# A change to a kernel

A Trainium2 kernel in raw Bass. Each change is traced through the code before it is run; then its result is given, and at the end why.

## The inputs

The reference program's inputs, by name, type and shape:

~~~text
x: float32 [128, 64, 1024]
cond_128: float32 [128, 128]
fside_S_0: float32 [64]
L0_cond_W0: float32 [128, 128]
L0_cond_b0: float32 [128]
L0_cond_W1: float32 [128, 128]
L0_cond_b1: float32 [128]
L0_cond_W2: float32 [128, 8]
L0_cond_b2: float32 [8]
L0_cond_weight: float32 [8, 64, 64, 1]
L0_cond_bias_k: float32 [8, 64]
L0_attn_w_qkv: float32 [1536, 1024]
L0_attn_b_qkv: float32 [1536]
L0_attn_w_o: float32 [1024, 512]
L0_attn_b_o: float32 [1024]
L0_cond2_weight: float32 [64, 16, 9]
L0_cond2_c_weight: float32 [64, 128]
L0_ffn_kernel: bool [1024, 1024]
L0_ffn_scale: float32 []
~~~

## The kernel

This version passes the check below. Parts that the changes do not touch are left out, as marked.

~~~python
from contextlib import ExitStack
import numpy as np
import concourse.bass as bass
from concourse import mybir
F32 = mybir.dt.float32
F32R = mybir.dt.float32r
BF16 = mybir.dt.bfloat16
U8 = mybir.dt.uint8
ALU = mybir.AluOpType
ACT = mybir.ActivationFunctionType
AX = mybir.AxisListType
# ... lines 12 to 17 stand in the diff
HP = HEADS // 2
QKV = 3 * PART
EXPERTS = 8
TAPS, PAD = 9, 4
GROUPS = 4
GC = SEQ // GROUPS
PH = P // GC
NJ = HID // PH
# ... lines 26 to 36 stand in the diff
    with eng.Fori(loop_from // 2, loop_to // 2) as r:
        step(r, 0)
        step(r, 1)
    for s in range(loop_to, last + 1):
        step(s // 2, s % 2)
def build(nc, x, cond, fside, w0, b0, w1, b1, w2, b2, experts, bias_k,
          w_qkv, b_qkv, w_o, b_o, conv_w, ctx_w, ffn_k, ffn_scale, out):
# ... lines 44 to 51 left out
    with ExitStack() as whole:
        def sb(name, shape, dt=F32):
            return whole.enter_context(nc.sbuf_tensor(name, shape, dt))
        ident = sb("ident", [P, P])
        with ExitStack() as setup:
            setup_tiles = setup_tensors(nc, setup)
        late = Late()
        late.wo_rows = sb("wo_rows", [P, PH, PART])
        late.kernel_u8 = sb("kernel_u8", [P, PH, HID], U8)
        late.conv_rows = sb("conv_rows", [SEQ, GC, TAPS])
# ... lines 62 to 68 stand in the diff
        late.wo_hi = sb("wo_hi", [P, HP, HID], F32R)
        late.wo_lo = sb("wo_lo", [P, HP, HID], F32R)
        late.bands = sb("bands", [P, 2, GROUPS, P])
        late.vals = sb("vals_in", [P, 2, HP, P])
        late.x_sb = sb("x_res", [P, 2, HID])
        attend(nc, x_rows, cond, fside, w0, b0, w1, b1, w2, b2, experts, bias_k, ctx_w, w_qkv, b_qkv,
               w_o, b_o, conv_w, ffn_k, ffn_scale, ident, setup_tiles, late, w_hi, w_lo, exp_d, mix_d, aggb_d, convb_d, vals_d)
        feed_forward(nc, x_rows, ident, late, convb_d, vals_d, x1_d, out_rows)
class Late:
    pass
class Setup:
    pass
# ... lines 81 to 87 stand in the diff
KS = PARTS * PARTS * EXPERTS
OG = P // EXPERTS
MIXES = SEQ * SEQ // BANK
def setup_tensors(nc, stack):
    def sb(name, shape, dt=F32):
        return stack.enter_context(nc.sbuf_tensor(name, shape, dt))
# ... lines 94 to 129 left out
def attend(nc, x_rows, cond, fside, w0, b0, w1, b1, w2, b2, experts, bias_k, ctx_w, w_qkv, b_qkv,
           w_o, b_o, conv_w, ffn_k, ffn_scale, ident, st, late, w_hi, w_lo, exp_d, mix_d, aggb_d, convb_d, vals_d):
    with ExitStack() as ctx:
        def sb(name, shape, dt=F32):
            return ctx.enter_context(nc.sbuf_tensor(name, shape, dt))
        def bank(name):
            return ctx.enter_context(nc.psum_tensor(name, [P, BANK], F32))
        def sem(name):
            return ctx.enter_context(nc.semaphore(name))
# ... lines 139 to 154 stand in the diff
        row_sum = sb("row_sum", [P, HEADS])
        row_inv = sb("row_inv", [P, HEADS])
        probs = sb("probs", [P, HEADS, P])
        probs_t = sb("probs_t", [P, HEADS, P])
        vals = sb("vals", [P, 2, HP, P])
# ... lines 160 to 178 stand in the diff
        rows_in = [sem(f"rows_in{n}") for n in range(WB)]
        zeroed, consts, masks = sem("zeroed"), sem("consts"), sem("masks")
        chain_pe, chain_act, chain_dve = sem("chain_pe"), sem("chain_act"), sem("chain_dve")
        mix_acc, mix_out = sem("mix_acc"), [sem("mix_out0"), sem("mix_out1")]
        mix_stored = [sem(f"mix_stored{n}") for n in range(MIX_SLOTS)]
        biases_stored, late_in = sem("biases_stored"), sem("late_in")
        attn_first = sem("attn_first")
# ... lines 186 to 197 stand in the diff
            gate(0)
            for f in range(FT):
# ... lines 200 to 205 left out
        def wt_out(w, n):
            f, half = n // 2, n % 2
            return w[:, 4 * half:4 * half + 4, f * P:(f + 1) * P]
        with nc.Block() as block:
# ... lines 210 to 216 stand in the diff
                        sp.dma_start(late.x_sb[:, n, :], x_rows[n]).then_inc(attn_first, 16)
                def load_tile(f):
# ... lines 219 to 221 left out
                def load_small(*loads):
                    for dst, src, done in loads:
                        sp.dma_start(dst, src).then_inc(done, 16)
# ... lines 225 to 228 left out
                def load_late():
                    sp.wait_ge(wt_acc, 2 * FT)
                    for dst, src in ((late.wo_rows[:, :, :], w_o.rearrange("(j p) n -> j p n", p=PH)),
# ... lines 232 to 235 left out
                        sp.dma_start(dst, src).then_inc(late_in, 16)
                def load_x(t, r, c):
                    if live(t - 2):
                        sp.wait_ge(y_added, 2 * (t - 1))
                    sp.dma_start(x_sb[:, c, :], x_rows[t]).then_inc(inputs_in[c], 16)
                def load_mix(t, r, c):
                    for b in range(2):
                        half = slice(SEQ * b, SEQ * b + SEQ)
                        sp.dma_start(mix_sb[half, c, half], mix_pairs[t, half, :]).then_inc(inputs_in[c], 16)
                    sp.dma_start(aggb_sb[:, c, :], aggb_d[t].to_broadcast([P, P])).then_inc(inputs_in[c], 16)
                def store(t, r, c):
# ... lines 247 to 262 stand in the diff
                           (st.w0[:, :], w0, w0_in),
                           (st.b0[:, :], b0.rearrange("(p a) -> p a", a=1), w0_in))
                load_tile(0)
                load_small((st.w1[:, :], w1, w1_in),
                           (st.b1[:, :], b1.rearrange("(p a) -> p a", a=1), w1_in),
                           (st.w2[:, :], w2, w2_in),
                           (st.b2[:, :], b2.rearrange("(a k) -> a k", a=1).to_broadcast([BATCH, EXPERTS]), w2_in))
# ... lines 270 to 283 left out
                for n in range(0, MIXES, 2):
                    store_mixed(n)
                    store_mixed(n + 1)
                    if n == 2:
# ... lines 288 to 290 left out
                        load_x(0, 0, 0)
                    if n < 4:
                        load_tile(8 + n // 2)
                sp.wait_ge(cleared, 3)
                sp.wait_ge(biases_stored, 32)
# ... lines 296 to 305 stand in the diff
                for c in range(2):
                    sp.wait_ge(vals_stored[c], 16 * (PAIRS // 2))
            @block.gpsimd
            def _(pool):
                nc.gpsimd.memset(ident[:, :], 0.0).then_inc(zeroed, 1)
                nc.gpsimd.memset(st.tri[:, :], 1.0).then_inc(zeroed, 1)
                pool.wait_ge(zeroed, 2)
                nc.gpsimd.affine_select(out=ident[:, :], in_=ident[:, :], compare_op=ALU.not_equal, fill=1.0,
# ... lines 314 to 319 left out
                def add_masked(t, r, c):
                    pool.wait_ge(scores_cut, t + 1)
# ... lines 322 to 338 stand in the diff
            def _(act):
                def gate(k):
                    if k == 1:
                        act.wait_ge(chain_pe, 2)
                        nc.scalar.activation(st.h1[:, :], qkv_ps[1][:, 0:BATCH], ACT.Gelu,
                                             bias=st.b0[:, 0:1]).then_inc(chain_act, 1)
                    if k == 2:
                        act.wait_ge(chain_pe, 3)
                        nc.scalar.activation(st.h2[:, :], qkv_ps[0][:, 0:BATCH], ACT.Gelu,
# ... lines 348 to 352 left out
                    if mixes_at(k) is not None:
# ... lines 354 to 357 left out
                        nc.scalar.activation(st.mix[:, n % MIX_SLOTS, :], mix_ps[0][:, :], ACT.Copy).then_inc(mix_out[0], 1)
                def tile_high(f):
                    for n in (2 * f, 2 * f + 1):
                        act.wait_ge(wt_acc, n + 1)
                        nc.scalar.activation(wt_out(w_hi, n), wt_ps[n % 4][:, :].rearrange("p (q f) -> p q f", q=4),
                                             ACT.Copy).then_inc(wt_hi, 1)
                def values_out(t, r, c):
# ... lines 365 to 391 stand in the diff
                    for b in range(2):
                        act.wait_ge(probs_turned, 2 * t + b + 1)
                        nc.scalar.activation(probs_t[:, 4 * b:4 * b + 4, :],
                                             y_ps[b][:, :].rearrange("p (a n) -> p a n", a=4),
                                             ACT.Copy).then_inc(probs_t_out, 1)
                def wo_high_part(*phases):
# ... lines 398 to 428 stand in the diff
                dve.wait_ge(consts, 2)
                for b in range(2):
                    rows = slice(SEQ * b, SEQ * b + SEQ)
                    last = nc.vector.tensor_copy(mask[rows, :], st.tri[rows, rows])
                last.then_inc(masks, 1)
                dve.wait_ge(masks, 1)
                nc.vector.tensor_scalar(masked[:, :], mask[:, :], -MASKED, MASKED, ALU.mult, ALU.add).then_inc(masks, 1)
                def gate(k):
                    if k == 0:
                        dve.wait_ge(chain_pe, 1)
                        nc.vector.tensor_copy(st.cond_t[:, :], qkv_ps[0][:, 0:BATCH]).then_inc(chain_dve, 1)
# ... lines 440 to 477 left out
                    if k == 4:
                        dve.wait_ge(chain_pe, 5)
                        nc.vector.tensor_copy(st.att_parts_t[:, :], qkv_ps[0][0:KS, 0:BATCH]).then_inc(chain_dve, 1)
                        nc.vector.tensor_copy(st.att_t[:, :], qkv_ps[0][0:EXPERTS, P:P + BATCH]).then_inc(chain_dve, 1)
                        nc.vector.tensor_copy(st.ctxw_t[:, :], qkv_ps[0][:, 2 * P:2 * P + SEQ]).then_inc(chain_dve, 1)
                    if k == 6:
                        dve.wait_ge(chain_pe, 7)
                        nc.vector.tensor_copy(st.aggb[:, :], qkv_ps[1][:, 0:SEQ]).then_inc(chain_dve, 1)
                        nc.vector.tensor_tensor(st.convb[:, :], qkv_ps[0][:, 0:SEQ], st.fside[:, :],
                                                ALU.add).then_inc(chain_dve, 1)
# ... lines 488 to 493 left out
                def tile_low(f):
                    for n in (2 * f, 2 * f + 1):
# ... lines 496 to 543 stand in the diff
                    nc.vector.reciprocal(row_inv[:, :], row_sum[:, :]).then_inc(inverted, 1)
                def normalise(t, r, c):
                    dve.wait_ge(inverted, t + 1)
                    if live(t - 1):
                        dve.wait_ge(probs_turned, 2 * t)
                    for b in range(2):
                        half = slice(SEQ * b, SEQ * b + SEQ)
                        for parity in range(2):
                            heads = slice(HP * parity, HP * parity + HP)
                            last = nc.vector.tensor_tensor(
                                probs[half, :, half].rearrange("p (a e) f -> p e a f", e=2)[:, parity],
                                exps[half, heads, :],
                                row_inv[half, heads].unsqueeze(2).to_broadcast([SEQ, HP, SEQ]), ALU.mult)
                    last.then_inc(probs_ready, 1)
                def add_bias(t, r, c):
                    for b in range(2):
                        chunks = slice(4 * b, 4 * b + 4)
                        dve.wait_ge(y_acc, 2 * t + b + 1)
                        if live(t - 1):
                            dve.wait_ge(y_low, 2 * t + b - 1)
                        nc.vector.tensor_tensor(y_sum[:, chunks, :], y_ps[b][:, :].rearrange("p (a n) -> p a n", a=4),
# ... lines 565 to 582 stand in the diff
                dve.wait_ge(pad_zero, 1)
# ... lines 584 to 590 stand in the diff
                    if k == 0:
                        pe.wait_ge(cond_in, 16)
                        pe.transpose(qkv_ps[0][:, 0:BATCH], st.cond[:, :], ident[:, :]).then_inc(chain_pe, 1)
                    if k == 1:
                        pe.wait_ge(w0_in, 32)
                        pe.wait_ge(chain_dve, 1)
                        pe.matmul(qkv_ps[1][:, 0:BATCH], st.w0[:, :], st.cond_t[:, :], start=True, stop=True).then_inc(chain_pe, 1)
                    if k == 2:
                        pe.wait_ge(w1_in, 32)
                        pe.wait_ge(chain_act, 1)
                        pe.matmul(qkv_ps[0][:, 0:BATCH], st.w1[:, :], st.h1[:, :], start=True, stop=True).then_inc(chain_pe, 1)
                    if k == 3:
                        pe.wait_ge(w2_in, 32)
                        pe.wait_ge(chain_act, 2)
                        pe.matmul(qkv_ps[1][:, 0:EXPERTS], st.h2[:, :], st.w2[:, :], start=True, stop=True).then_inc(chain_pe, 1)
# ... lines 606 to 626 left out
                def turn_tile(f):
                    pe.wait_ge(rows_in[f % WB], 16 * (f // WB + 1))
                    for n in (2 * f, 2 * f + 1):
                        if n >= 4:
                            pe.wait_ge(wt_lo, n - 3)
                        for q in range(4):
                            h = 4 * (n % 2) + q
                            last = pe.transpose(wt_ps[n % 4][:, q * P:(q + 1) * P],
                                                w_rows[f % WB][:, h * P:(h + 1) * P], ident[:, :])
                        last.then_inc(wt_acc, 1)
                def mix_x(t, r, c):
                    if isinstance(t, int) and t == 0:
# ... lines 639 to 703 stand in the diff
                def turn_wo(*phases):
# ... lines 705 to 750 stand in the diff
        def sb(name, shape, dt=F32):
            return ctx.enter_context(nc.sbuf_tensor(name, shape, dt))
        def bank(name):
            return ctx.enter_context(nc.psum_tensor(name, [P, BANK], F32))
# ... lines 755 to 760 stand in the diff
        conv_ps = [bank("conv_ps0"), bank("conv_ps1")]
# ... lines 762 to 771 stand in the diff
        attn_in = [sem("attn_in0"), sem("attn_in1")]
        convb_in = [sem("convb_in0"), sem("convb_in1")]
        x1_stored = [sem("x1_stored0"), sem("x1_stored1")]
        win_in = [sem("win_in0"), sem("win_in1")]
        x1_in = [sem("x1_in0"), sem("x1_in1")]
        out_stored = [sem("out_stored0"), sem("out_stored1")]
        edges, signed = sem("edges"), sem("signed")
        vals_high, vals_low = sem("vals_high"), sem("vals_low")
        x_biased = sem("x_biased")
        out_acc, x1_ready = sem("out_acc"), sem("x1_ready")
        conv_acc, conv_added, conv_high, conv_low = sem("conv_acc"), sem("conv_added"), sem("conv_high"), sem("conv_low")
        ffn_acc, result_ready = sem("ffn_acc"), sem("result_ready")
        FIRST, LOOP, ENDS, LAST = -3, 2, PAIRS - 4, PAIRS - 1
        H4 = PH // 2
        with nc.Block() as block:
            @block.sync
            def _(sp):
# ... lines 789 to 830 left out
            def _(pool):
# ... lines 832 to 850 left out
            def _(act):
# ... lines 852 to 870 left out
            def _(dve):
# ... lines 872 to 897 left out
                def finish(t, r, c):
# ... lines 899 to 901 left out
                    for b in range(2):
                        cols = slice(b * BANK, (b + 1) * BANK)
# ... lines 904 to 920 left out
            def _(pe):
                def project(t, r, c):
                    pe.wait_ge(vals_low, t + 1)
                    for b in range(2):
# ... lines 925 to 927 left out
                        for a in range(HP):
                            for v, w in ((vals_hi, wo_hi), (vals_hi, wo_lo), (vals_lo, wo_hi)):
                                last = pe.matmul(out_ps[b][:, :], v[:, c, a, :], w[:, a, b * BANK:(b + 1) * BANK],
# ... lines 931 to 933 left out
                def convolve(t, r, c):
                    pe.wait_ge(win_in[c], 16 * PH * (r + 1))
                    for g in range(BG):
                        if g % 4 == 0 and live(t - 1):
                            pe.wait_ge(conv_added, 2 * t + g // 4 - 1)
                        for d in range(2):
                            last = pe.matmul(conv_ps[g // 4][:, (g % 4) * P:(g % 4 + 1) * P],
# ... lines 941 to 944 left out
                def feed(t, r, c):
# ... lines 946 to 948 left out
                    for b in range(2):
# ... lines 950 to 952 left out
                        for p in range(PH):
                            for m in (conv_hi, conv_lo):
                                last = pe.matmul(ffn_ps[b][:, :], m[:, c, p].rearrange("p g o -> p (g o)"), signs[:, p, b * BANK:(b + 1) * BANK],
# ... lines 956 to 986 left out
~~~

## The check

Each version is built for the chip and then run in the instruction-level simulator with its race detector on. The run must end, and the outputs must be finite and agree with the reference within bounds. A version can fail by a data race, a semaphore race, a deadlock, NaN or inf, wrong values, a read of memory that it has not written, or a refusal by the build. The simulator fills memory that was never written with NaN and refuses most reads of bytes that still belong to an earlier tile.

## Change 1, to the kernel above

~~~diff
--- before.py
+++ after.py
@@ -12,6 +12,7 @@
 P = 128
 BATCH, SEQ, HID = 128, 64, 1024
 PAIRS = BATCH // 2
+QUADS = PAIRS // 2
 HC = HID // P
 HEADS, HEAD = 8, 64
 PART = HEADS * HEAD
@@ -26,11 +27,13 @@
 BG = 2 * GROUPS
 BANK = 512
 MASKED = -10000.0
-def live(t):
-    return not isinstance(t, int) or 0 <= t < PAIRS
+def live(t, steps=PAIRS):
+    return not isinstance(t, int) or 0 <= t < steps
 def at(r, c, d):
     r2, c2 = r + (c + d) // 2, (c + d) % 2
     return 2 * r2 + c2, r2, c2
+def pair(q, e):
+    return 2 * q + e, q, e
 def run_steps(eng, step, first, loop_from, loop_to, last):
     for s in range(first, loop_from):
         step(s // 2, s % 2)
@@ -62,7 +65,7 @@
         late.bo = sb("bo_sb", [P, HID])
         late.scale = sb("scale_sb", [P, 1])
         late.conv_pad = sb("conv_pad", [SEQ, CK, GC])
-        late.x1_res = sb("x1_res", [P, 2, PH, NJ])
+        late.conv = sb("conv", [P, PH, BG, GC])
         with ExitStack() as weights:
             w_hi = weights.enter_context(nc.sbuf_tensor("w_hi", [P, HC, QKV], F32R))
             w_lo = weights.enter_context(nc.sbuf_tensor("w_lo", [P, HC, QKV], F32R))
@@ -81,7 +84,7 @@
 CK = 24
 FT = QKV // P
 WB = 7
-OWN = 2
+OWN = 1
 MIX_SLOTS = 4
 EARLY = 9
 PARTS = 3
@@ -139,16 +142,16 @@
         sb("weights_rest", [P, 2 * HC * QKV - (2 * HP * HID + 2 * GROUPS * P + 2 * HP * P + 2 * HID)])
         mask = sb("mask", [P, SEQ])
         masked = sb("masked", [P, SEQ])
-        bias_sb = sb("bias_sb", [P, QKV])
+        qk_bias = sb("qk_bias", [P, 2 * HP])
+        v_bias = sb("v_bias", [P, PART])
         x_sb = sb("x_sb", [P, 2, HID])
         mix_sb = sb("mix_sb", [P, 2, P])
         aggb_sb = sb("aggb_sb", [P, 2, P])
         y_sum = sb("y_sum", [P, HC, P])
-        y_hi = sb("y_hi", [P, 2, HC, P], F32R)
-        y_lo = sb("y_lo", [P, 2, HC, P], F32R)
-        qk = sb("qk", [P, 2, PART])
+        y_hi = sb("y_hi", [P, 2, HC, 2 * P], F32R)
+        y_lo = sb("y_lo", [P, 2, HC, 2 * P], F32R)
         v_sb = sb("v_sb", [P, 2, PART])
-        qk_t = sb("qk_t", [P, 2, HP, P])
+        qk_t = sb("qk_t", [P, 2 * HP, 2 * P])
         scores = sb("scores", [P, HEADS, SEQ])
         row_max = sb("row_max", [P, HEADS])
         exps = sb("exps", [P, HEADS, SEQ])
@@ -160,19 +163,18 @@
         qkv_ps = [bank("qkv_ps0"), bank("qkv_ps1")]
         y_ps = [bank("y_ps0"), bank("y_ps1")]
         score_ps = [bank("score_ps0"), bank("score_ps1")]
-        turn_ps = [bank("turn_ps0"), bank("turn_ps1")]
+        vals_ps = [bank("vals_ps0"), bank("vals_ps1")]
         inputs_in = [sem("inputs_in0"), sem("inputs_in1")]
         bias_in, cleared = sem("bias_in"), sem("cleared")
         y_acc, y_added, y_high, y_low = sem("y_acc"), sem("y_added"), sem("y_high"), sem("y_low")
         qkv_acc, qkv_out = sem("qkv_acc"), sem("qkv_out")
-        turned, qk_t_out = sem("turned"), sem("qk_t_out")
         scores_acc, scores_cut, scores_masked = sem("scores_acc"), sem("scores_cut"), sem("scores_masked")
         maxed, shifted, exped, summed, inverted = (sem("maxed"), sem("shifted"), sem("exped"), sem("summed"),
                                                    sem("inverted"))
         probs_ready, probs_turned, probs_t_out = sem("probs_ready"), sem("probs_turned"), sem("probs_t_out")
         vals_acc, vals_out = sem("vals_acc"), sem("vals_out")
         vals_stored = [sem("vals_stored0"), sem("vals_stored1")]
-        FIRST, LOOP, ENDS, LAST = -1, 4, PAIRS - 2, PAIRS + 1
+        FIRST, LOOP, ENDS, LAST = -1, 2, QUADS - 2, QUADS
         cond_in, w0_in, w1_in, w2_in, biases_in, experts_in = (sem("cond_in"), sem("w0_in"), sem("w1_in"), sem("w2_in"),
                                                                sem("biases_in"), sem("experts_in"))
         experts_split, parts_stored, parts_in = sem("experts_split"), sem("parts_stored"), sem("parts_in")
@@ -186,12 +188,13 @@
         wo_turned, wo_high, wo_low = sem("wo_turned"), sem("wo_high"), sem("wo_low")
         pad_zero, padded = sem("pad_zero"), sem("padded")
         bands_turned, bands_out = sem("bands_turned"), sem("bands_out")
-        wo_ps = [qkv_ps[0], qkv_ps[1], turn_ps[1]]
+        wo_ps = qkv_ps
         wt_acc, wt_hi, wt_lo = sem("wt_acc"), sem("wt_hi"), sem("wt_lo")
-        wt_ps = [score_ps[0], score_ps[1], turn_ps[0], turn_ps[1]]
+        wt_ps = score_ps + vals_ps
         mix_ps = [y_ps[0], y_ps[1]]
         w_rows = [st.w_rows[:, n, :] for n in range(OWN)] + [
-            probs_t[:, :, :].rearrange("p a n -> p (a n)"), qk[:, :, :].rearrange("p a n -> p (a n)"),
+            probs_t[:, :, :].rearrange("p a n -> p (a n)"), qk_t[:, 0:HP, :].rearrange("p a n -> p (a n)"),
+            qk_t[:, HP:2 * HP, :].rearrange("p a n -> p (a n)"),
             v_sb[:, :, :].rearrange("p a n -> p (a n)"), vals[:, :, :, :].rearrange("p s a n -> p (s a n)"),
             y_sum[:, :, :].rearrange("p a n -> p (a n)")]
         def run_setup(gate, tile, step):
@@ -210,7 +213,7 @@
             @block.sync
             def _(sp):
                 def load_first_attention():
-                    sp.wait_ge(qkv_acc, 3 * PAIRS)
+                    sp.wait_ge(qkv_acc, 6 * QUADS)
                     for n in range(2):
                         sp.wait_ge(vals_stored[n], 16)
                         sp.dma_start(late.vals[:, n, :, :].rearrange("p a n -> p (a n)"), vals_d[n]).then_inc(attn_first, 16)
@@ -247,16 +250,17 @@
                     sp.wait_ge(vals_out, t + 1)
                     sp.dma_start(vals_d[t], vals[:, c, :, :].rearrange("p a n -> p (a n)")).then_inc(vals_stored[c], 16)
                 def step(r, c):
-                    if live(at(r, c, 2)[0]):
-                        if not isinstance(r, int) or at(r, c, 0)[0] >= 0:
-                            load_x(*at(r, c, 2))
-                        load_mix(*at(r, c, 2))
-                    if live(at(r, c, -2)[0]):
-                        store(*at(r, c, -2))
-                    if isinstance(r, int) and at(r, c, 0)[0] == 1:
+                    q = at(r, c, 0)[0]
+                    for e in range(2):
+                        if live(q + 2, QUADS):
+                            load_x(*pair(q + 2, e))
+                            load_mix(*pair(q + 2, e))
+                        if live(q - 1, QUADS):
+                            store(*pair(q - 1, e))
+                        if isinstance(q, int) and q == QUADS and e == 0:
+                            load_first_attention()
+                    if isinstance(q, int) and q == 0:
                         load_late()
-                    if isinstance(r, int) and at(r, c, 0)[0] == PAIRS:
-                        load_first_attention()
                 mix_pairs = mix_d.rearrange("(t b) i o -> t (b i) o", b=2)
                 load_small((st.cond[:, :], cond, cond_in),
                            (st.experts[:, :], experts.rearrange("k (g o) i a -> (k g) (o i a)", g=OG), experts_in),
@@ -296,10 +300,13 @@
                 for n in range(MIX_SLOTS):
                     sp.wait_ge(mix_stored[n], 16 * (MIXES // MIX_SLOTS))
                 load_mix(0, 0, 0)
+                load_x(1, 0, 1)
                 load_tile(10)
                 load_tile(11)
-                load_x(1, 0, 1)
-                sp.dma_start(bias_sb[:, :], b_qkv.rearrange("(a n) -> a n", a=1).to_broadcast([P, QKV])).then_inc(bias_in, 16)
+                load_mix(1, 0, 1)
+                load_small(*[(qk_bias[:, n:n + 1], b_qkv[n * P:(n + 1) * P].rearrange("(p a) -> p a", a=1), bias_in)
+                             for n in range(2 * HP)],
+                           (v_bias[:, :], b_qkv[2 * PART:].rearrange("(a n) -> a n", a=1).to_broadcast([P, PART]), bias_in))
                 run_steps(sp, step, FIRST, LOOP, ENDS, LAST)
                 sp.wait_ge(late_in, 80)
                 sp.wait_ge(attn_first, 64)
@@ -322,17 +329,20 @@
                     nc.gpsimd.tensor_tensor(scores[:, :, :], scores[:, :, :],
                                             masked[:, :].unsqueeze(1).to_broadcast([P, HEADS, SEQ]),
                                             ALU.add).then_inc(scores_masked, 1)
-                def low_part(t, r, c):
+                def low_part(t, r, c, slot):
                     for b in range(2):
                         chunks = slice(4 * b, 4 * b + 4)
                         pool.wait_ge(y_high, 2 * t + b + 1)
-                        nc.gpsimd.tensor_tensor(y_lo[:, c, chunks, :], y_sum[:, chunks, :],
-                                                y_hi[:, c, chunks, :].bitcast(F32), ALU.subtract).then_inc(y_low, 1)
+                        nc.gpsimd.tensor_tensor(y_lo[:, slot, chunks, c * P:(c + 1) * P], y_sum[:, chunks, :],
+                                                y_hi[:, slot, chunks, c * P:(c + 1) * P].bitcast(F32),
+                                                ALU.subtract).then_inc(y_low, 1)
                 def step(r, c):
-                    if live(at(r, c, -1)[0]):
-                        add_masked(*at(r, c, -1))
-                    if live(at(r, c, 1)[0]):
-                        low_part(*at(r, c, 1))
+                    q = at(r, c, 0)[0]
+                    for e in range(2):
+                        if live(q - 1, QUADS):
+                            add_masked(*pair(q - 1, e))
+                        if live(q + 1, QUADS):
+                            low_part(*pair(q + 1, e), at(r, c, 1)[2])
                 run_steps(pool, step, FIRST, LOOP, ENDS, LAST)
                 nc.gpsimd.memset(late.conv_pad[:, :, :], 0.0).then_inc(pad_zero, 1)
             @block.scalar
@@ -365,27 +375,20 @@
                     act.wait_ge(vals_acc, t + 1)
                     if live(t - 2):
                         act.wait_ge(vals_stored[c], 16 * r)
-                    nc.scalar.activation(vals[:, c, :, :], turn_ps[0][:, :].rearrange("p (a n) -> p a n", a=HP),
+                    nc.scalar.activation(vals[:, c, :, :], vals_ps[c][:, :].rearrange("p (a n) -> p a n", a=HP),
                                          ACT.Copy).then_inc(vals_out, 1)
                 def exponent(t, r, c):
                     act.wait_ge(shifted, t + 1)
                     if live(t - 1):
                         act.wait_ge(probs_ready, t)
                     nc.scalar.activation(exps[:, :, :], scores[:, :, :], ACT.Exp).then_inc(exped, 1)
-                def high_part(t, r, c):
-                    if live(t - 2):
-                        act.wait_ge(qkv_acc, 3 * (t - 1))
+                def high_part(t, r, c, slot):
+                    if live(r - 2, QUADS):
+                        act.wait_ge(qkv_acc, 6 * (r - 1))
                     for b in range(2):
                         chunks = slice(4 * b, 4 * b + 4)
                         act.wait_ge(y_added, 2 * t + b + 1)
-                        nc.scalar.activation(y_hi[:, c, chunks, :], y_sum[:, chunks, :], ACT.Copy).then_inc(y_high, 1)
-                def qk_turned_out(t, r, c):
-                    if live(t - 1):
-                        act.wait_ge(scores_acc, t)
-                    for j in range(2):
-                        act.wait_ge(turned, 2 * t + j + 1)
-                        nc.scalar.activation(qk_t[:, j, :, :], turn_ps[j][:, :].rearrange("p (a n) -> p a n", a=HP),
-                                             ACT.Copy).then_inc(qk_t_out, 1)
+                        nc.scalar.activation(y_hi[:, slot, chunks, c * P:(c + 1) * P], y_sum[:, chunks, :], ACT.Copy).then_inc(y_high, 1)
                 def probs_turned_out(t, r, c):
                     if live(t - 1):
                         act.wait_ge(vals_acc, t)
@@ -398,31 +401,38 @@
                     for n in phases:
                         act.wait_ge(wo_turned, n + 1)
                         nc.scalar.activation(late.wo_hi[:, :, n * P:(n + 1) * P],
-                                             wo_ps[n % 3][:, :].rearrange("p (a n) -> p a n", a=HP),
+                                             wo_ps[n % 2][:, :].rearrange("p (a n) -> p a n", a=HP),
                                              ACT.Copy).then_inc(wo_high, 1)
                 def step(r, c):
-                    if live(at(r, c, -2)[0]):
-                        values_out(*at(r, c, -2))
-                    ending = isinstance(r, int) and at(r, c, 0)[0] == PAIRS
+                    q = at(r, c, 0)[0]
+                    ending = isinstance(q, int) and q == QUADS
                     if ending:
-                        wo_high_part(0, 1, 2, 3)
-                    if live(at(r, c, -1)[0]):
-                        exponent(*at(r, c, -1))
+                        wo_high_part(0, 1)
+                    if live(q - 1, QUADS):
+                        exponent(*pair(q - 1, 0))
                     if ending:
-                        wo_high_part(4)
-                    if live(at(r, c, 1)[0]):
-                        high_part(*at(r, c, 1))
-                    if live(at(r, c, 0)[0]):
-                        qk_turned_out(*at(r, c, 0))
-                    if live(at(r, c, -1)[0]):
-                        probs_turned_out(*at(r, c, -1))
+                        wo_high_part(2, 3)
+                    if live(q + 1, QUADS):
+                        high_part(*pair(q + 1, 0), at(r, c, 1)[2])
+                    if live(q - 1, QUADS):
+                        probs_turned_out(*pair(q - 1, 0))
+                        exponent(*pair(q - 1, 1))
+                        values_out(*pair(q - 1, 0))
+                    if ending:
+                        wo_high_part(4, 5)
+                    if live(q + 1, QUADS):
+                        high_part(*pair(q + 1, 1), at(r, c, 1)[2])
+                    if live(q - 1, QUADS):
+                        probs_turned_out(*pair(q - 1, 1))
+                        values_out(*pair(q - 1, 1))
+                    if ending:
+                        wo_high_part(6, 7)
                 run_setup(gate, tile_high, step)
                 run_steps(act, step, 0, LOOP, ENDS, LAST)
-                wo_high_part(5, 6, 7)
                 for d in range(2):
                     act.wait_ge(bands_turned, d + 1)
                     nc.scalar.activation(late.bands[:, d, :, :].rearrange("p g (q o) -> p q g o", q=PH),
-                                         wo_ps[(PH + d) % 3][:, :].rearrange("p (q g o) -> p q g o", q=PH, g=GROUPS),
+                                         wo_ps[(PH + d) % 2][:, :].rearrange("p (q g o) -> p q g o", q=PH, g=GROUPS),
                                          ACT.Copy).then_inc(bands_out, 1)
             @block.vector
             def _(dve):
@@ -496,48 +506,47 @@
                         dve.wait_ge(wt_hi, n + 1)
                         nc.vector.tensor_tensor(wt_out(w_lo, n), wt_ps[n % 4][:, :].rearrange("p (q f) -> p q f", q=4),
                                                 wt_out(w_hi, n).bitcast(F32), ALU.subtract).then_inc(wt_lo, 1)
-                def qkv_part_out(t, r, c, j):
-                    if isinstance(t, int) and t == 0 and j == 0:
-                        dve.wait_ge(bias_in, 16)
-                    dve.wait_ge(qkv_acc, 3 * t + j + 1)
-                    if j < 2:
-                        if live(t - 1):
-                            dve.wait_ge(turned, 2 * t + j - 1)
-                        dst = qk[:, j, :]
-                    else:
-                        if live(t - 2):
-                            dve.wait_ge(vals_acc, t - 1)
-                        dst = v_sb[:, c, :]
-                    nc.vector.tensor_tensor(dst, qkv_ps[(c + j) % 2][:, :], bias_sb[:, j * PART:(j + 1) * PART],
+                def qk_part_out(q, i):
+                    if isinstance(q, int) and q == 0 and i == 0:
+                        dve.wait_ge(bias_in, 16 * (2 * HP + 1))
+                    dve.wait_ge(qkv_acc, 6 * q + i + 1)
+                    if live(q - 1, QUADS):
+                        dve.wait_ge(scores_acc, 2 * q)
+                    nc.vector.tensor_tensor(qk_t[:, 2 * i:2 * i + 2, :],
+                                            qkv_ps[i % 2][:, :].rearrange("p (a n) -> p a n", a=2),
+                                            qk_bias[:, 2 * i:2 * i + 2].unsqueeze(2).to_broadcast([P, 2, 2 * P]),
                                             ALU.add).then_inc(qkv_out, 1)
+                def v_out(t, q, e):
+                    dve.wait_ge(qkv_acc, 6 * q + 4 + e + 1)
+                    if live(t - 2):
+                        dve.wait_ge(vals_acc, t - 1)
+                    nc.vector.tensor_tensor(v_sb[:, e, :], qkv_ps[e][:, :], v_bias[:, :], ALU.add).then_inc(qkv_out, 1)
                 def wo_low_part(*phases):
                     for n in phases:
                         dve.wait_ge(wo_high, n + 1)
                         nc.vector.tensor_tensor(late.wo_lo[:, :, n * P:(n + 1) * P],
-                                                wo_ps[n % 3][:, :].rearrange("p (a n) -> p a n", a=HP),
+                                                wo_ps[n % 2][:, :].rearrange("p (a n) -> p a n", a=HP),
                                                 late.wo_hi[:, :, n * P:(n + 1) * P].bitcast(F32),
                                                 ALU.subtract).then_inc(wo_low, 1)
                 def softmax(t, r, c):
-                    ending = isinstance(t, int) and t == PAIRS - 1
-                    dve.wait_ge(scores_acc, t + 1)
+                    ending = isinstance(t, int) and t >= PAIRS - 2
+                    dve.wait_ge(scores_acc, 2 * (r + 1))
                     if live(t - 1):
                         dve.wait_ge(exped, t)
                     for parity in range(2):
                         last = nc.vector.tensor_tensor(
                             scores[:, HP * parity:HP * parity + HP, :],
-                            score_ps[parity][:, 0:HP * SEQ].rearrange("p (a f) -> p a f", a=HP),
+                            score_ps[parity][:, c * HP * SEQ:(c + 1) * HP * SEQ].rearrange("p (a f) -> p a f", a=HP),
                             mask[:, :].unsqueeze(1).to_broadcast([P, HP, SEQ]), ALU.mult)
                     last.then_inc(scores_cut, 1)
                     if ending:
-                        wo_low_part(0, 1)
+                        wo_low_part(2 * c, 2 * c + 1)
                     dve.wait_ge(scores_masked, t + 1)
                     nc.vector.tensor_reduce(row_max[:, :], scores[:, :, :], AX.X, ALU.max).then_inc(maxed, 1)
                     dve.wait_ge(maxed, t + 1)
                     nc.vector.tensor_tensor(scores[:, :, :], scores[:, :, :],
                                             row_max[:, :].unsqueeze(2).to_broadcast([P, HEADS, SEQ]),
                                             ALU.subtract).then_inc(shifted, 1)
-                    if ending:
-                        wo_low_part(2)
                     dve.wait_ge(exped, t + 1)
                     nc.vector.tensor_reduce(row_sum[:, :], exps[:, :, :], AX.X, ALU.add).then_inc(summed, 1)
                     dve.wait_ge(summed, t + 1)
@@ -565,18 +574,29 @@
                                                 aggb_sb[:, c, :].unsqueeze(1).to_broadcast([P, 4, P]),
                                                 ALU.add).then_inc(y_added, 1)
                 def step(r, c):
-                    t = at(r, c, 0)[0]
-                    if live(t):
-                        qkv_part_out(*at(r, c, 0), 0)
-                    if live(at(r, c, -1)[0]):
-                        softmax(*at(r, c, -1))
-                        normalise(*at(r, c, -1))
-                    if live(t):
-                        qkv_part_out(*at(r, c, 0), 1)
-                    if live(at(r, c, 1)[0]):
-                        add_bias(*at(r, c, 1))
-                    if live(t):
-                        qkv_part_out(*at(r, c, 0), 2)
+                    q = at(r, c, 0)[0]
+                    if live(q, QUADS):
+                        qk_part_out(q, 0)
+                    if live(q - 1, QUADS):
+                        softmax(*pair(q - 1, 0))
+                        normalise(*pair(q - 1, 0))
+                    if live(q, QUADS):
+                        qk_part_out(q, 1)
+                    if live(q + 1, QUADS):
+                        add_bias(*pair(q + 1, 0))
+                    if live(q - 1, QUADS):
+                        softmax(*pair(q - 1, 1))
+                    if live(q, QUADS):
+                        qk_part_out(q, 2)
+                    if live(q - 1, QUADS):
+                        normalise(*pair(q - 1, 1))
+                    if live(q, QUADS):
+                        qk_part_out(q, 3)
+                    if live(q + 1, QUADS):
+                        add_bias(*pair(q + 1, 1))
+                    if live(q, QUADS):
+                        v_out(*pair(q, 0))
+                        v_out(*pair(q, 1))
                 run_setup(gate, tile_low, step)
                 dve.wait_ge(cleared, 3)
                 run_steps(dve, step, 0, LOOP, ENDS, LAST)
@@ -584,7 +604,7 @@
                 dve.wait_ge(late_in, 80)
                 nc.vector.tensor_copy(late.conv_pad[:, 7:7 + TAPS, :],
                                       late.conv_rows[:, :, :].rearrange("o i k -> o k i")).then_inc(padded, 1)
-                wo_low_part(3, 4, 5, 6, 7)
+                wo_low_part(4, 5, 6, 7)
             @block.tensor
             def _(pe):
                 def gate(k):
@@ -639,65 +659,73 @@
                         for b in range(2):
                             pe.wait_ge(mix_out[b], MIXES // 2)
                     pe.wait_ge(inputs_in[c], 64 * (r + 1))
-                    if live(t - 3):
-                        pe.wait_ge(probs_t_out, 2 * (t - 2))
+                    if live(t - 5):
+                        pe.wait_ge(probs_t_out, 2 * (t - 4))
+                    if live(t - 1):
+                        pe.wait_ge(y_added, 2 * t)
                     for h in range(HC):
                         last = pe.matmul(y_ps[h // 4][:, (h % 4) * P:(h % 4 + 1) * P], x_sb[:, c, h * P:(h + 1) * P],
                                          mix_sb[:, c, :], start=True, stop=True)
                         if h % 4 == 3:
                             last.then_inc(y_acc, 1)
-                def qkv_part(t, r, c, j):
-                    if isinstance(t, int) and t == 0:
-                        pe.wait_ge(wt_lo, 2 * (j + 1) * PART // P)
+                def bank_ready(q, i):
+                    if isinstance(q, int) and q == 0:
+                        pe.wait_ge(wt_lo, min(4 * (i + 1), 2 * FT) if i < 4 else 2 * FT)
                         pe.wait_ge(chain_dve, 16)
-                    if j == 0:
-                        pe.wait_ge(y_low, 2 * (t + 1))
-                    if not isinstance(t, int) or 3 * t + j >= 2:
-                        pe.wait_ge(qkv_out, 3 * t + j - 1)
+                    if not isinstance(q, int) or 6 * q + i >= 2:
+                        pe.wait_ge(qkv_out, 6 * q + i - 1)
+                def qk_part(q, i, slot):
+                    if i == 0:
+                        pe.wait_ge(y_low, 4 * (q + 1))
+                    bank_ready(q, i)
+                    for half in range(2):
+                        cols = slice((2 * i + half) * P, (2 * i + half + 1) * P)
+                        n = 0
+                        for h in range(HC):
+                            for w, y in ((w_hi, y_hi), (w_hi, y_lo), (w_lo, y_hi)):
+                                last = pe.matmul(qkv_ps[i % 2][:, half * 2 * P:(half + 1) * 2 * P], w[:, h, cols], y[:, slot, h, :],
+                                                 start=(n == 0), stop=(n == 3 * HC - 1))
+                                n += 1
+                    last.then_inc(qkv_acc, 1)
+                def v_part(q, e, slot):
+                    bank_ready(q, 4 + e)
                     n = 0
                     for h in range(HC):
                         for y, w in ((y_hi, w_hi), (y_hi, w_lo), (y_lo, w_hi)):
-                            last = pe.matmul(qkv_ps[(c + j) % 2][:, :], y[:, c, h, :], w[:, h, j * PART:(j + 1) * PART],
+                            last = pe.matmul(qkv_ps[e][:, :], y[:, slot, h, e * P:(e + 1) * P], w[:, h, 2 * PART:3 * PART],
                                              start=(n == 0), stop=(n == 3 * HC - 1))
                             n += 1
                     last.then_inc(qkv_acc, 1)
-                def turn_qk(t, r, c):
+                def score(t, r, c):
+                    pe.wait_ge(qkv_out, 6 * r + 4)
                     if live(t - 2):
-                        pe.wait_ge(vals_out, t - 1)
-                    for j in range(2):
-                        pe.wait_ge(qkv_out, 3 * t + j + 1)
-                        for a in range(HP):
-                            last = pe.transpose(turn_ps[j][:, a * P:(a + 1) * P], qk[:, j, a * P:(a + 1) * P], ident[:, :])
-                        last.then_inc(turned, 1)
-                def score(t, r, c):
-                    pe.wait_ge(qk_t_out, 2 * (t + 1))
-                    if live(t - 1):
-                        pe.wait_ge(scores_cut, t)
+                        pe.wait_ge(scores_cut, 2 * r)
                     pe.nop(nofuse=True)
                     for a in range(HP):
                         for b in range(2):
                             rows = slice(SEQ * b, SEQ * b + SEQ)
                             for parity in range(2):
                                 head = slice(HEAD * parity, HEAD * parity + HEAD)
-                                last = pe.matmul(score_ps[parity][rows, a * SEQ:(a + 1) * SEQ],
-                                                 qk_t[head, 0, a, rows], qk_t[head, 1, a, rows], start=True, stop=True)
+                                cols = slice(c * P + SEQ * b, c * P + SEQ * b + SEQ)
+                                last = pe.matmul(score_ps[parity][rows, (c * HP + a) * SEQ:(c * HP + a + 1) * SEQ],
+                                                 qk_t[head, a, cols], qk_t[head, HP + a, cols], start=True, stop=True)
                     last.then_inc(scores_acc, 1)
                 def turn_probs(t, r, c):
                     pe.wait_ge(probs_ready, t + 1)
-                    pe.wait_ge(y_added, min(2 * (t + 3), 2 * PAIRS) if isinstance(t, int) else 2 * (t + 3))
+                    pe.wait_ge(y_added, min(2 * (t + 5), 2 * PAIRS) if isinstance(t, int) else 2 * (t + 5))
                     for head in range(HEADS):
                         last = pe.transpose(y_ps[head // 4][:, (head % 4) * P:(head % 4 + 1) * P], probs[:, head, :], ident[:, :])
                         if head % 4 == 3:
                             last.then_inc(probs_turned, 1)
                 def values(t, r, c):
                     pe.wait_ge(probs_t_out, 2 * (t + 1))
-                    if live(t + 1):
-                        pe.wait_ge(qk_t_out, 2 * t + 3)
+                    if live(t - 2):
+                        pe.wait_ge(vals_out, t - 1)
                     pe.nop(nofuse=True)
                     for a in range(HP):
                         for parity in range(2):
                             head = 2 * a + parity
-                            last = pe.matmul(turn_ps[0][HEAD * parity:HEAD * parity + HEAD, a * P:(a + 1) * P],
+                            last = pe.matmul(vals_ps[c][HEAD * parity:HEAD * parity + HEAD, a * P:(a + 1) * P],
                                              v_sb[:, c, head * HEAD:(head + 1) * HEAD], probs_t[:, head, :],
                                              start=True, stop=True)
                     last.then_inc(vals_acc, 1)
@@ -705,46 +733,59 @@
                     for n in phases:
                         if n == 0:
                             pe.wait_ge(late_in, 80)
-                            pe.wait_ge(qkv_out, 3 * PAIRS)
-                            pe.wait_ge(qk_t_out, 2 * PAIRS)
-                        if n >= 3:
-                            pe.wait_ge(wo_low, n - 2)
+                            pe.wait_ge(qkv_out, 6 * QUADS)
+                        if n >= 2:
+                            pe.wait_ge(wo_low, n - 1)
                         for a in range(HP):
-                            last = pe.transpose(wo_ps[n % 3][:, a * P:(a + 1) * P], late.wo_rows[:, n, a * P:(a + 1) * P],
+                            last = pe.transpose(wo_ps[n % 2][:, a * P:(a + 1) * P], late.wo_rows[:, n, a * P:(a + 1) * P],
                                                 ident[:, :])
                         last.then_inc(wo_turned, 1)
                 def turn_bands():
                     pe.wait_ge(padded, 1)
                     for d in range(2):
-                        pe.wait_ge(wo_low, PH + d - 2)
+                        pe.wait_ge(wo_low, PH + d - 1)
                         for q in range(PH):
                             first = 7 + PH * d - q
-                            last = pe.transpose(wo_ps[(PH + d) % 3][:, q * SEQ:(q + 1) * SEQ],
+                            last = pe.transpose(wo_ps[(PH + d) % 2][:, q * SEQ:(q + 1) * SEQ],
                                                 late.conv_pad[:, first:first + PH, :].rearrange("o k i -> o (k i)"),
                                                 ident[0:SEQ, 0:SEQ])
                         last.then_inc(bands_turned, 1)
                 def step(r, c):
-                    t = at(r, c, 0)[0]
-                    if live(t):
-                        qkv_part(*at(r, c, 0), 0)
-                    if live(at(r, c, -2)[0]):
-                        values(*at(r, c, -2))
-                    if live(at(r, c, -1)[0]):
-                        score(*at(r, c, -1))
-                    if isinstance(t, int) and t == PAIRS:
-                        turn_wo(0, 1, 2, 3, 4)
-                    if live(t):
-                        qkv_part(*at(r, c, 0), 1)
-                    if live(at(r, c, 1)[0]):
-                        mix_x(*at(r, c, 1))
-                    if live(t):
-                        qkv_part(*at(r, c, 0), 2)
-                        turn_qk(*at(r, c, 0))
-                    if live(at(r, c, -1)[0]):
-                        turn_probs(*at(r, c, -1))
+                    q, _, slot = at(r, c, 0)
+                    if live(q, QUADS):
+                        qk_part(q, 0, slot)
+                    if live(q - 1, QUADS):
+                        score(*pair(q - 1, 0))
+                        score(*pair(q - 1, 1))
+                    if isinstance(q, int) and q == QUADS:
+                        turn_wo(0, 1, 2, 3)
+                    if live(q, QUADS):
+                        qk_part(q, 1, slot)
+                    if live(q + 1, QUADS):
+                        mix_x(*pair(q + 1, 0))
+                    if live(q, QUADS):
+                        qk_part(q, 2, slot)
+                    if live(q - 1, QUADS):
+                        turn_probs(*pair(q - 1, 0))
+                    if live(q, QUADS):
+                        qk_part(q, 3, slot)
+                    if live(q - 1, QUADS):
+                        values(*pair(q - 1, 0))
+                    if isinstance(q, int) and q == QUADS:
+                        turn_wo(4, 5)
+                    if live(q + 1, QUADS):
+                        mix_x(*pair(q + 1, 1))
+                    if live(q, QUADS):
+                        v_part(q, 0, slot)
+                    if live(q - 1, QUADS):
+                        turn_probs(*pair(q - 1, 1))
+                    if live(q, QUADS):
+                        v_part(q, 1, slot)
+                    if live(q - 1, QUADS):
+                        values(*pair(q - 1, 1))
                 run_setup(gate, turn_tile, step)
                 run_steps(pe, step, 0, LOOP, ENDS, LAST)
-                turn_wo(5, 6, 7)
+                turn_wo(6, 7)
                 turn_bands()
 def feed_forward(nc, x_rows, ident, late, convb_d, vals_d, x1_d, out_rows):
     with ExitStack() as ctx:
@@ -755,6 +796,7 @@
         def sem(name):
             return ctx.enter_context(nc.semaphore(name))
         wo_hi, wo_lo, bands, vals, x_sb = late.wo_hi, late.wo_lo, late.bands, late.vals, late.x_sb
+        conv = late.conv
         signs = sb("signs", [P, PH, HID], F32R)
         out_ps = [bank("out_ps0"), bank("out_ps1")]
         ffn_ps = [bank("ffn_ps0"), bank("ffn_ps1")]
@@ -762,10 +804,9 @@
         vals_hi = sb("vals_hi", [P, 2, HP, P], F32R)
         vals_lo = sb("vals_lo", [P, 2, HP, P], F32R)
         x1 = sb("x1", [P, 2, PH, NJ])
-        x1_res = late.x1_res
+        x1_res = sb("x1_res", [P, 2, PH, NJ])
         win = sb("win", [P, 2, BG, NJ + 1])
         convb_sb = sb("convb_sb", [P, 2, BG, GC])
-        conv = sb("conv", [P, PH, BG, GC])
         conv_hi = sb("conv_hi", [P, 2, PH, BG, GC], F32R)
         conv_lo = sb("conv_lo", [P, 2, PH, BG, GC], F32R)
         result = sb("result", [P, 2, HID])
~~~

### Trace

1. Hunks in order.
 - Constants: QUADS = 32; `live` takes steps; `pair(q, e)` gives (2q+e, q, e).
 - `late.x1_res` becomes `late.conv`; OWN goes 2→1, and `w_rows` gains a second half of `qk_t`.
 - SBUF: `bias_sb`, `qk` go; `qk_bias`, `v_bias`, wider `y_hi`/`y_lo` and `qk_t` come. PSUM: `turn_ps` becomes `vals_ps`. `turned` and `qk_t_out` go.
 - SP: loads two pairs per step. Pool, ACT, DVE, PE: each step covers one quad; Q and K are produced already transposed.
 - wo phases use two banks instead of three. feed_forward takes `conv` from late and `x1_res` locally.

2. Space per partition. Removed: `bias_sb` 6144, `qk` 4096, old `qk_t` 4096, `y_hi`/`y_lo` 8192 each. Added: `qk_bias` 32, `v_bias` 2048, `qk_t` 8·256·4 = 8192, `y_hi`/`y_lo` 16384 each. Net inside attend: 43040 − 30720 = +12320. `x1_res` is 2·1024·4 = 8192 and `conv` is 2·8·64·... With SEQ 64, GROUPS 4: GC = 16, PH = 8, NJ = 128. `x1_res` = 2·8·128·4 = 8192; `conv` = 8·8·16·4 = 4096. Late falls by 4096. OWN drops one `w_rows` tile of 4096 in setup. While attend is live the net is +12320 − 4096 − 4096 = +4128. The total is not formed; growth is small. In feed_forward `conv` and `x1_res` only exchange scopes, so the sum there is unchanged.

3. Setup weight slots. WB = 7: OWN 1, `probs_t`, two halves of `qk_t` (4·256 = 1024 each), `v_sb`, `vals`, `y_sum` make seven of 1024 fp32. Tile f is in slot f % 7. `y_sum` is slot 6: tile 6; FT = 12, so tiles 7..11 use slots 0..4. Could `y_sum` be written by add_bias while tile 6 is unread? First add_bias is at q = -1 inside `run_setup`, whose order is left out. DVE `add_bias` waits `y_acc`, and PE runs mix_x after whatever tiles come before it. The old code had the same arrangement with `y_sum` last. Where is EARLY = 9 used: tiles 0..9 before the step presumably, lines left out. Slots 2 and 3 (`qk_t`): tiles 2, 9 and 3, 10. Slot 4 (`v_sb`): tiles 4, 11. First write of `qk_t` is `qk_part_out(0, 0)` after `qkv_acc` ≥ 1.

4. Is that write after tile 9 and 10 are turned? PE's `bank_ready(0, 0)` waits `wt_lo` ≥ 4, i.e. tiles 0 and 1 only. If PE turned tiles 9–11 later than `qk_part(0, 0)`, slot 2 would be overwritten. `run_steps(pe, step, 0, ...)` follows `run_setup(gate, turn_tile, step)`, so s = 0 (q = 0) comes after every tile in PE's queue; the Trainium skill states that TensorE matmuls start and complete in program order. So `qkv_acc` = 1 implies tiles 0–11 turned. This holds for `v_sb` too. `probs_t` slot 1 (tiles 1, 8) is written later still.

5. Weight waits. `wt_lo` after tile f is 2f+2. Bank i uses Q/K column chunks 2i and 2i+1, tiles 2i, 2i+1: 4(i+1) is exact for i < 4 (4, 8, 12, 16); V needs tiles 8–11, 24 = 2·FT. Exact. `chain_dve` 16 is unchanged.

6. SP load counts. `inputs_in[c]`: x 16 + two mix halves 32 + aggb 16 = 64 per pair; `mix_x` waits 64(r+1). Prologue: x(0), mix(0), x(1), mix(1). Step q = -1 (FIRST -1, so s = -1: r = -1, c = 1): `at(-1, 1, 0)` = -1; q + 2 = 1 loads pairs 2, 3. Q = 0 loads 4, 5. `load_x(2)` waits `y_added` ≥ 2(t−1) = 2: pair 0 added. `load_mix(2)` overwrites `mix_sb[0]` and `aggb_sb[0]` after that wait in SP order; `y_added` 2 needs add_bias(0), which needs all of pair 0's matmuls. Good. Pair 3 waits 4. Could pair 2's increments meet pair 0's wait? Pair 2's DMA is issued after pair 0's use. Closed. Last: q = 29 loads 62, 63.

7. The old order loaded mixes in the store-mix phase; `load_mix(1)` now sits after the `mix_stored` waits, before `run_steps`. Could `load_tile(10)` ahead of it block? It waits only for slot 3's tile 3 turned.

8. SP at q = 1..: `store(0)` at q = 1 waits `vals_out` 1. Before it, `load_x(6)` waits `y_added` ≥ 10, pair 4, which add_bias gives in step q = 1 (q + 1 = 2, e = 0). For `load_x(7)`, 12: pair 5, at DVE q = 1. Store(1) comes after. ACT `values_out(2)` waits `vals_stored[0]` ≥ 16·1, store(0), issued before SP's later blocks: after `load_x(6)`. Values_out(2) is in step 2. No cycle: SP store(0) needs y_added 10, which needs DVE step 1.

9. DVE step q = 1, in order: qk_part_out(1,0), softmax(0), normalise(0), qk_part_out(1,1), add_bias(4), softmax(1), ... `qk_part_out(1, 0)` waits `scores_acc` ≥ 2: PE scores 0 and 1 follow qk_part(1, 0), needing `qkv_out` ≥ 4 from q = 0 and no `scores_cut` (t < 2). Fine. PE qk_part(1,1): `qkv_out` ≥ 6+1−1 = 6, from v_out(1). qk_part(1,2) needs 7; DVE gives that first. mix_x(4) needs `y_added` ≥ 8, done in step 0; `probs_t_out` for live(t−5): t = 4 none. turn_probs(0) waits `probs_ready` 1, `y_added` ≥ 10: DVE add_bias(4). Add_bias(4) waits `y_acc` 9, 10 from mix_x(4) before it, and `y_low` 2t+b−1 = 7, 8.

10. Does ACT keep up? exponent(0) waits `shifted` 1; high_part(4) waits `y_added` 9 and `qkv_acc` ≥ 6(r−1) = 6 for r = 2 (slot 0 of quad 0): PE past quad 0. probs_turned_out(0) needs `probs_turned`; exponent(1) needs `shifted` 2, DVE softmax(1), which waits `exped` ≥ 1 and `scores_masked` 2. Pool order: add_masked(0), low_part(4), add_masked(1), low_part(5). Low_part(4) waits `y_high` from ACT high_part(4), after exponent(0). Softmax(1) needs add_masked(1) after low_part(4): fine. exponent(1) is after probs_turned_out(0), which needs turn_probs(0) on PE after qk_part(1, 2): `qkv_out` ≥ 7. DVE step 1 has given 7. Closed.
 Then PE qk_part(1,3) needs `qkv_out` ≥ 8 (done before add_bias(4)); values(0) needs `probs_t_out` 2. mix_x(5): `y_added` ≥ 10 and no probs_t wait (t = 5: `live(0)` yes, so `probs_t_out` ≥ 2). v_part(1,0) needs 9 from qk_part_out(1,2), after softmax(1), after exponent(1)? Softmax(1) waits `exped` 2 for the sum; exponent(1) follows probs_turned_out(0). No dependence on v_part. turn_probs(1): `probs_ready` 2, `y_added` 12 from add_bias(5), DVE after qk_part_out(1,3). v_part(1,1) needs 10. Values(1). No cycle.

11. y_ps sharing: mix_x(5) after probs_t_out 2, turn_probs(1) after y_added 12; mix_x(6) in step 2 has `probs_t_out` ≥ 4. Every handover is waited on. In the first steps mix_x(1) waits `y_added` 2.

12. PSUM in score and v: `score_ps[parity]` holds pair c in columns c·256..; 4·64 = 256, so two fit in 512. DVE softmax(0) reads after `scores_acc` ≥ 2, both written; next writes at score(2) wait `scores_cut` ≥ 2r = 2 for t = 2, both old pairs. score(3) likewise. No bank conflict. `vals_ps[c]`: written by values, read by ACT; values(t) waits `vals_out` ≥ t−1.
 `v_sb`: v_out(t) waits `vals_acc` ≥ t−1; `v_out(2)` needs values(0). Does values(0) wait for v_out? values(0) needs probs_t_out(2), and v_out(0) sits on qkv_out ordering: score waits only `6r+4`. PE's bank_ready(1, 1) before it waits `qkv_out` 6. Closed for q < 32; for pairs 62, 63 in step q = 32 there is no qk_part, so values(62) has `probs_t_out` ≥ 126, which chains through probs_ready: normalise(62) is in DVE step 32 after v_out(63) in queue. However, same-engine completion: turn_wo(0) waits `qkv_out` ≥ 192, before values. Closed.

13. ACT/DVE share of one bank in `qkv_ps`: two groups with `start` in one bank half by half (cols 0–255, 256–511). The second `start` clears the bank's bits, but the first half is complete; data stay. Closed. Matmul moving width 256, M 128, F32R.

14. `qk_part_out` writes [P, 2, 256] from PSUM viewed (a n), with `qk_bias[:, 2i:2i+2]` broadcast: chunk 2i+half, partition = feature. K lies at chunks 4–7 = HP + a. `bias_in` = 16·9 = 144, matching nine loads. `qk_bias` single-column DMAs of 128 elements are like `b0`. Score: lhsT `qk_t[head, a, cols]`, feature a·128 + parity·64: head 2a + parity; score_ps[parity] index a. Exps in parity order, as `normalise` expects. Right.

15. Slot and loop: `at(r, c, 1)[2]` is 1−c, PE's slot is c: quad q+1 writes slot of parity q+1. The Fori body covers q = 2r, 2r+1 for r from 1 to 14; then s = 30, 31, 32. LOOP 2: q = 2 fits live(t−5) with t = 6: live in loop. bank_ready symbolic fine. `min(2(t+5), 128)`: q = 30 in static, t = 58..; last symbolic q = 29, t ≤ 57: 124 ≤ 128. `load_x` at q = 29 pairs 62, 63 in loop; right. high_part(62) at q = 30.
 In the loop r and q: `pair(q, e)` gives t = 2q + e with q = 2r + c an expression; `16 * r` fine. `live(t−2)` symbolic is true; at q = 2, t = 2.. with q−1 = 1, t = 2: 16·1 right.

16. SP `load_late` at q = 0: formerly at t = 1; it waits wt_acc 24. late.wo_rows are whole-scope tensors unless they alias setup; declared separately. `load_first_attention` is at q = 32, e = 0 after store(62): waits `qkv_acc` 192 because late.vals, x_sb overlay the weights region (names under `weights_rest`). It waits `vals_stored[n]` ≥ 16. Order fine.

17. ACT ending: wo_high(0,1) with PE turn_wo(0..3): phase 2 waits `wo_low` 1. DVE gives wo_low in softmax(62) after scores_cut: needs wo_high 1, 2. ACT runs wo_high(0,1) first. exponent(62) next needs `shifted`, DVE after wo_low(0,1). Then wo_high(2,3): PE phases 2, 3. softmax(63) has wo_low(2,3): after normalise(62), needing exponent(62). PE then turn_probs(62), values(62) needs probs_turned_out(62) after wo_high(2,3). turn_wo(4,5) needs `wo_low` 3, 4: DVE softmax(63). ACT exponent(63) precedes wo_high(4,5); needs shifted 64, fine; values_out(62) needs values(62). turn_probs(63) after. wo_high(6,7) on ACT needs turn_wo(6,7), `wo_low` 5, 6 from DVE's tail after late_in and pad_zero. Pool's pad_zero follows its loop. No cycle. wo_hi overlays w_hi: qkv_acc complete since `qkv_out` 192.

18. Race on `late.wo_hi` against w_hi reads closed by that. `wo_ps[n%2]` phase 2 after `wo_low` 1. Bands d = 0: wo_low ≥ 7, phase 6 bank; d = 1: 8. Right.

19. Forgotten waits: `qk_t` overwritten by qk_part_out only after `scores_acc` 2q. `y_lo` slot: low_part waits `y_high`, which follows qkv_acc. `exps` next exponent waits `probs_ready`. `row_sum`, `probs` as before. Pool's scores add: waits scores_cut. `probs_t` write: `vals_acc` ≥ t.

20. `late.conv` and `x1_res` in feed_forward. `x1_res` now sits where attend's tensors were, and the Block boundary separates. Is the first x1_res write after everything? attend's block ends; all DMAs are waited, including `vals_stored` at 16·32.

21. Weighing: the riskiest new access is the overwrite of `qk_t` used as weight slots, closed by PE order before `qkv_acc` 1. The unknown that remains is run_setup's order and the +4128 bytes. The forecast is a pass.

Verdict before the run: it passes the check (chance of passing: 71 in 100).

### Result

The version passed the check.

## Why change 1 passed

A near version failed with a data race:

~~~text
PsumBankConflict: PSUM bank conflict (core 0): DVE READ(score_ps0) and the earlier PE WRITE(score_ps0) both use PSUM bank 4, partitions 0-31, and nothing orders them: the earlier instruction is PE instruction #10318 and engine DVE is only synchronized with PE instructions through #10305.
Prior Instruction I-3809 :  PE Matmult out=[dt.float32@score_ps0_set+448:[[512, 64], [1, 64]]] in=[dt.float32@qk_t_set+1920:[[2048, 64], [1, 64]], dt.float32@qk_t_set+896:[[2048, 64], [1, 64]]] start_tensor_calc=True stop_tensor_calc=True tile_size=(64, 64) tile_position=(0, 0) 
[cut]
~~~

From that version to this one:

~~~diff
--- before.py
+++ after.py
@@ -531,5 +531,5 @@
                 def softmax(t, r, c):
                     ending = isinstance(t, int) and t >= PAIRS - 2
-                    dve.wait_ge(scores_acc, t + 1)
+                    dve.wait_ge(scores_acc, 2 * (r + 1))
                     if live(t - 1):
                         dve.wait_ge(exped, t)
@@ -700,5 +700,5 @@
                     pe.wait_ge(qkv_out, 6 * r + 4)
                     if live(t - 2):
-                        pe.wait_ge(scores_cut, t - 1)
+                        pe.wait_ge(scores_cut, 2 * r)
                     pe.nop(nofuse=True)
                     for a in range(HP):
~~~

The place most likely to break is `score_ps`. Each bank now holds two pairs: pair c writes from column `c * HP * SEQ`, 0 or 256. PE may therefore write one pair's columns while DVE reads the other's. Disjoint columns do not help, since the message and the Trainium skill's PSUM page both guard by bank and partition quadrant.

Two waits keep the engines apart. `dve.wait_ge(scores_acc, 2 * (r + 1))` holds softmax until both pairs are scored. `pe.wait_ge(scores_cut, 2 * r)` holds the next quad's scores until both old pairs are cut.

The near version waited for `t + 1` and `t - 1`. For an even t, `t + 1` covers only that pair. Its message names a PE write at `score_ps0_set+448` = 256 + 3·64: c = 1, a = 3, b = 0, parity 0, the 13th matmul of an odd pair. DVE had seen PE through #10305; #10318 is 13 later, so #10305 is likely the even pair's last matmul, and the read likely the even pair's softmax. The other wait, `t - 1` = 2r − 1 at c = 0, does not by itself cover the old odd pair, but `pe.wait_ge(qkv_out, 6 * r + 4)` above it already does: in DVE's queue `qk_part_out(r, 3)` follows the softmax of pair 2r − 1, which waits on `scores_masked` and so on its own cut. The message therefore turns on the softmax wait; neither line was run alone.

On a chip. No chip run of this version is shown, and a pass in the simulator leaves that open.

The trace in hindsight. The forecast was right, and step 12 decided it: "after `scores_acc` ≥ 2, both written", with score(2) behind `scores_cut` 2. Step 2 is false at "+12320 − 4096 − 4096 = +4128": the `setup` stack exits before `late` is built, so the `w_rows` saving is not additive; the attend total grows by 8224 bytes, and step 21 repeats the error. Step 16 is false at "declared separately": for the same reason late tensors may reuse setup's bytes, and `sp.wait_ge(wt_acc, 2 * FT)` orders the loads after the last weight turn. Step 7 is false at "The old order loaded mixes in the store-mix phase": the diff's context shows `load_mix(0, 0, 0)` already after the `mix_stored` waits, and the old `load_mix` of pair 1 came from the first step, where `at(-1, 1, 2)` gives t = 1. Step 10's "no probs_t wait" for mix_x(5) is false, as its own parenthesis says. Steps 3 and 4 rest on the left-out body of `run_setup`, step 7 also on that of `load_tile`. The pass settles the doubts about space and setup order under the check.

To carry over. When a change packs two steps' results into one PSUM bank, check that the reader waits for both writes and that the next writer waits for both reads, because columns do not separate engines in a bank.
